# A change to a kernel

A Trainium2 kernel in raw Bass. Each change is traced through the code before it is run; then its result is given, and at the end why.

## The inputs

From the reference program:

~~~python
kernel_name = 'mk_hybrid_d2_jaxref_r4_5d9b63'
~~~

The reference program's inputs, by name, type and shape:

~~~text
L0_attn_a_x: float32 [8, 512, 256]
L0_attn_a_W_q: float32 [256, 256]
L0_attn_a_W_k: float32 [256, 256]
L0_attn_a_W_v: float32 [256, 256]
L0_attn_a_W_o: float32 [256, 256]
L0_attn_a_W_down_kv: float32 [256, 64]
L0_attn_a_W_up_k: float32 [64, 256]
L0_attn_a_W_up_v: float32 [64, 256]
L0_attn_b_Wqkv: float32 [256, 768]
L0_attn_b_Wo: float32 [256, 256]
L0_ffn_Wg: float32 [256, 256]
L0_ffn_bg: float32 [256]
L0_ffn_We: float32 [8, 256, 256]
L0_ffn_be: float32 [8, 256]
L1_attn_a_qkv_w: float32 [768, 256]
L1_attn_a_out_w: float32 [256, 256]
L1_attn_a_out_b: float32 [256]
L1_attn_b_w_dk: float32 [256, 128]
L1_attn_b_b_dk: float32 [128]
L1_attn_b_w_dv: float32 [256, 128]
L1_attn_b_b_dv: float32 [128]
L1_attn_b_w_uk: float32 [128, 256]
L1_attn_b_b_uk: float32 [256]
L1_attn_b_w_uv: float32 [128, 256]
L1_attn_b_b_uv: float32 [256]
L1_attn_b_w_o: float32 [256, 256]
L1_attn_b_b_o: float32 [256]
L1_ffn_Wr: float32 [256, 8]
L1_ffn_W1: float32 [8, 256, 1024]
L1_ffn_W2: float32 [8, 1024, 256]
~~~

## The kernel

This version passes the check below. Parts that the changes do not touch are left out, as marked.

~~~python
from contextlib import ExitStack
import numpy as np
import concourse.bass as bass
from concourse import mybir
F32, BF16, F16 = mybir.dt.float32, mybir.dt.bfloat16, mybir.dt.float16
I32, U32 = mybir.dt.int32, mybir.dt.uint32
ALU, ACT, AX = mybir.AluOpType, mybir.ActivationFunctionType, mybir.AxisListType
P = 128
NB, S, D = 8, 512, 256
H, HD = 16, 16
E = 8
F = 1024
# ... lines 13 to 26 left out
ROW_W, STATS, RSTD_COL, GATE, TOKEN, TOKEN_LAST = D + 8, slice(D, D + 2), D + 2, D + 4, D + 5, D + 6
# ... lines 28 to 33 left out
XPLACES = 3
RANKED = [range(0, 1), range(1, 2), range(2, 4), range(4, 6), range(6, 8)]
def dispatch(pool, g, rows, xe, tiles, scattered, paced_by=None):
# ... lines 37 to 42 left out
def routed_small(nc, g, ins, results):
    X, MV, RSTD, XN, slot, weight = (g[n] for n in ("X", "MV", "RSTD", "XN", "slot", "weight"))
    ident, con, xe, ye = g["ident"], g["con"], g["xe"], g["ye"]
    RING, NQ = 8, NT // 4
    with ExitStack() as ctx:
        def sb(name, shape, dt):
            return ctx.enter_context(nc.sbuf_tensor(f"{g['layer']}_{name}", shape, dt))
        def sem(name):
            return nc.alloc_semaphore(f"{g['layer']}_{name}")
# ... lines 52 to 58 left out
        xnT, lg = sb("xnT", [P, 2, 2, S], F32), sb("lg", [P, 4, 2, D], F32)
# ... lines 60 to 70 left out
        xin, xT = sb("xin", [P, RING, D], F32), sb("xT", [P, 2, 2, P], F32)
# ... lines 72 to 235 left out
            def link(ins_):
                done[0] += 1
                ins_.then_inc(steps, 1)
                dve.wait_ge(steps, done[0])
# ... lines 240 to 285 left out
                link(dve.tensor_tensor(past[:, :, :], con["tiles"].unsqueeze(2).to_broadcast([P, EXPERT_TILES, E]),
                                       blk_inc[:, :].unsqueeze(1).to_broadcast([P, EXPERT_TILES, E]), ALU.is_ge))
# ... lines 288 to 315 left out
class Results:
# ... lines 317 to 321 left out
        self.scaled, self.added, self.stats, self.aggregated = (
            nc.alloc_semaphore(f"{layer}_{n}") for n in ("scaled", "added", "stats", "aggregated"))
# ... lines 324 to 337 left out
    def add(self, dve, q, st):
        g = self.g
        X, XN = g["X"], g["XN"]
# ... lines 341 to 358 left out
def routed_large(nc, g, ins, last_layer):
    X, XN, slot, rows = g["X"], g["XN"], g["slot"], g["rows"]
    token = TOKEN_LAST if last_layer else TOKEN
    to = ins["out"] if last_layer else g["next_rows"]
# ... lines 363 to 366 left out
    QT = CAP // P
    with ExitStack() as ctx:
        def sb(name, shape, dt):
            return ctx.enter_context(nc.sbuf_tensor(f"{g['layer']}x_{name}", shape, dt))
        def sem(name):
            return nc.alloc_semaphore(f"{g['layer']}x_{name}")
# ... lines 373 to 377 left out
        wg, xnT = sb("wg", [P, 2, 32], F32), sb("xnT", [P, 2, 2, S], F32)
# ... lines 379 to 390 left out
            wtop, top2, diag = sb("wtop", [P, 2, 2], F32), sb("top2", [2, 1], F32), sb("diag", [2, 2], F32)
            power, inverse, wscale = sb("power", [P, 2], F32), sb("inverse", [P, 2], F32), sb("wscale", [P, 2, 2], F32)
            ones2 = sb("ones2", [2, P], F32)
        xin, xT = sb("xin", [P, XPLACES, QT, ROW_W], F32), sb("xT", [P, 2, 2, 2, S], F16)
# ... lines 395 to 411 left out
        x_high, h_high, h_taken = sem("x_high"), sem("h_high"), sem("h_taken")
        gates_scaled = sem("gates_scaled")
        w_tops, tops_turned, tops_masked, tops_spread = (sem(n) for n in ("w_tops", "tops_turned", "tops_masked",
                                                                          "tops_spread"))
        scales_ready, w_high, w_scaled = sem("scales_ready"), sem("w_high"), sem("w_scaled")
# ... lines 417 to 499 left out
        def _(pe):
# ... lines 501 to 548 left out
            def turn(j, p):
# ... lines 550 to 557 left out
            PRODUCTS = ((0, 0), (0, 1), (1, 0))
# ... lines 559 to 610 left out
        def _(act):
# ... lines 612 to 634 left out
            def high_part(e, k):
# ... lines 636 to 641 left out
                act.activation(piece(w16[:, p, 0], k), piece(w32[:, p], k), ACT.Copy,
                               scale=wscale[:, p, k // 2:k // 2 + 1]).then_inc(w_high, 1)
            def scaled(e, k):
                p = e % 2
                act.activation(piece(w32[:, p], k), piece(w32[:, p], k), ACT.Copy,
                               scale=wscale[:, p, k // 2:k // 2 + 1]).then_inc(w_scaled, 1)
# ... lines 648 to 667 left out
        def _(dve):
            done = [0]
            def link(ins_):
                done[0] += 1
                ins_.then_inc(steps, 1)
                dve.wait_ge(steps, done[0])
# ... lines 674 to 766 left out
            def weight_tops(e, half):
# ... lines 768 to 771 left out
                dve.tensor_reduce(wtop[:, e % 2, half:half + 1], w32[:, e % 2, half, :], AX.X, ALU.max,
                                  apply_absolute_value=True).then_inc(w_tops, 1)
# ... lines 774 to 778 left out
                dve.tensor_scalar(diag[:, :], g["ident"][0:2, 0:2], top2[:, 0:1], None, ALU.mult).then_inc(tops_masked, 1)
# ... lines 780 to 836 left out
def global_tensors(nc, ctx):
    def sb(name, shape, dt):
        return ctx.enter_context(nc.sbuf_tensor(name, shape, dt))
    rows = sb("X", [P, NT, ROW_W], F32)
    g = {"rows": rows, "X": rows[:, :, 0:D], "MV": rows[:, :, STATS],
         "RSTD": rows[:, :, RSTD_COL:RSTD_COL + 2].rearrange("p t c -> p c t"), "ids": sb("ids", [P, 2 * NT], I32),
         "ident": sb("ident_sb", [P, P], F32), "identb": sb("identb", [P, P], BF16), "eps": sb("eps", [P, 1], F32),
         "before": sb("before", [P, P], BF16), "ones": sb("ones", [P, P], BF16),
         "con_sb": sb("con_sb", [P, CON_WIDTH], F32),
         "blank": sb("blank", [P, ROW_W], F32), "cleared": nc.alloc_semaphore("cleared"),
         "xe": [nc.dram_tensor(f"dispatched{h}", [HALF_SLOTS, D], F32, kind="Internal").ap() for h in range(2)],
         "ye": [nc.dram_tensor(f"results{h}", [HALF_SLOTS, D], F32, kind="Internal").ap() for h in range(2)],
# ... lines 849 to 851 left out
         "next_rows": nc.dram_tensor("next_rows", [T, D + 2], F32, kind="Internal").ap()}
# ... lines 853 to 857 left out
def clears(g):
# ... lines 859 to 863 left out
    for xe in (*g["xe"], g["cap_xe"]):
        tiles = xe.shape[0] // P
# ... lines 866 to 868 left out
def routed_layer(nc, g, ins, capacity, last_layer=False, then=None):
    with ExitStack() as ctx:
        def sb(name, shape, dt):
            return ctx.enter_context(nc.sbuf_tensor(f"{g['layer']}_{name}", shape, dt))
# ... lines 873 to 883 left out
            "tiles": np.arange(EXPERT_TILES),
# ... lines 885 to 891 left out
def prepare(nc, g, w, folded):
# ... lines 893 to 897 left out
    with ExitStack() as ctx:
        X, MV = g["X"], g["MV"]
        before = ctx.enter_context(nc.sbuf_tensor("before_f", [P, P], F32))
# ... lines 901 to 904 left out
        kb = ctx.enter_context(nc.sbuf_tensor("fold_kb", [P, 2], F32))
        vb = ctx.enter_context(nc.sbuf_tensor("fold_vb", [P, 2], F32))
        vbw = ctx.enter_context(nc.sbuf_tensor("fold_vbw", [P, 2, P], F32))
        xb = ctx.enter_context(nc.sbuf_tensor("fold_xb", [P, D], F32))
        psF = ctx.enter_context(nc.psum_tensor("fold_products", [P, 8, S], F32))
        def sem(name):
            return nc.alloc_semaphore(f"fold_{name}")
# ... lines 912 to 1008 left out
            dve.tensor_copy(g["before"][:, :], before[:, :])
def mha_layer(nc, g, ins, decay, scale, project_q, biased, aside=(), results=None):
    X, MV, RSTD = g["X"], g["MV"], g["RSTD"]
    ident, identb = g["ident"], g["identb"]
# ... lines 1013 to 1020 left out
    if decay:
        PV_AT = 3
        USES = [(0, "xT0"), (1, "xT1"), (4, "k0"), (6, "q0"), (8, "mT1"), (9, "OT3"), (12, "aT0"), (14, "k1"), (17, "q1"),
                (18, "aT1"), (22, "OT0"), (24, "mT2"), (26, "v0"), (29, "v1"), (33, "Wo0"), (36, "Wo1"), (38, "OT1"),
                (40, "mT3"), (54, "OT2"), (56, "mT0")]
        BEGIN = {"k0": 2, "q0": 5, "k1": 13, "q1": 16, "v0": 25, "v1": 28, "Wo0": 32, "Wo1": 34}
        ROTATE_AT, MIDDLE_AT = [6, 7, 10, 14, 18, 21, 25, 28], [11, 14, 17, 21, 24, 27, 31, 34]
    elif project_q:
        PV_AT = 2
        USES = [(0, "xT0"), (1, "xT1"), (4, "k0"), (7, "q0"), (8, "mT1"), (9, "OT3"), (12, "k1"), (15, "q1"), (16, "aT0"),
                (17, "aT1"), (21, "OT0"), (24, "mT2"), (27, "v0"), (29, "v1"), (37, "OT1"), (40, "mT3"), (43, "Wo0"),
                (45, "Wo1"), (53, "OT2"), (56, "mT0")]
        BEGIN = {"k0": 3, "q0": 5, "k1": 11, "q1": 13, "v0": 25, "v1": 28, "Wo0": 41, "Wo1": 44}
        ROTATE_AT, MIDDLE_AT = [6, 9, 21, 24], [13, 17, 28, 32]
    else:
        PV_AT = 2
        USES = [(0, "xT0"), (1, "xT1"), (4, "k0"), (7, "OT3"), (8, "mT1"), (12, "k1"), (13, "aT0"), (15, "aT1"),
                (21, "OT0"), (24, "mT2"), (27, "v0"), (29, "v1"), (37, "OT1"), (40, "mT3"), (43, "Wo0"), (45, "Wo1"),
                (53, "OT2"), (56, "mT0")]
        BEGIN = {"k0": 3, "k1": 11, "v0": 25, "v1": 28, "Wo0": 41, "Wo1": 44}
        ROTATE_AT, MIDDLE_AT = [6, 8, 21, 24], [13, 17, 28, 32]
# ... lines 1042 to 1063 left out
    RING = 3 if decay else 4
# ... lines 1065 to 1076 left out
    def emptied(tag, b, name):
        if tag != "mid":
            return use(tag, b, name) // 2 + 1
        return (b - 1) * (len(MID) // 2) + (use(tag, 1, name) // 2 + 1)
# ... lines 1081 to 1083 left out
    with ExitStack() as ctx:
        def sb(name, shape, dt):
            return ctx.enter_context(nc.sbuf_tensor(f"{g['layer']}_{name}", shape, dt))
        def sem(name):
            return nc.alloc_semaphore(f"{g['layer']}_{name}")
        psA = ctx.enter_context(nc.psum_tensor(f"{g['layer']}_scores_q", [P, 3, S], F32))
        psB = ctx.enter_context(nc.psum_tensor(f"{g['layer']}_scores_k", [P, 2, S], F32))
        psO = ctx.enter_context(nc.psum_tensor(f"{g['layer']}_out_heads", [P, S], F32))
        psM = ctx.enter_context(nc.psum_tensor(f"{g['layer']}_work", [P, 2, S], F32))
        wk, wv, wo = (sb(n, [P, 2, D], F32) for n in ("wk", "wv", "wo"))
        wq = sb("wq", [P, 2, D], F32) if project_q else None
        xn, xnT = sb("xn", [P, 4, D], F32), sb("xnT", [P, 2, S], F32)
# ... lines 1096 to 1101 left out
        Vaug = sb("Vaug", [P, 2, 4, H, 32], F32)
# ... lines 1103 to 1122 left out
        loaded_by = {name: sem(f"{name}_loaded") for name, _ in ins["load"]}
        loaded = loaded_by["wk"]
        folded = sem("folded")
        ones_set, ones_spread = sem("ones_set"), sem("ones_spread")
# ... lines 1127 to 1129 left out
        m_ready = sem("work_ready")
# ... lines 1131 to 1146 left out
        tiles = {"wq": wq, "wk": wk, "wv": wv, "wo": wo, "tab": tab}
# ... lines 1148 to 1267 left out
        def _(pe):
            def work(tag, b, nb, name, halves=(0, 1)):
# ... lines 1270 to 1288 left out
                elif kind == "v":
                    for t in halves:
                        for c in range(2):
                            tok = (2 * n + t) * P
# ... lines 1293 to 1307 left out
                elif kind == "Wo":
                    for t in halves:
                        for c in range(2):
                            tok = (2 * n + t) * P
# ... lines 1312 to 1405 left out
        def _(act):
# ... lines 1407 to 1415 left out
            def take(tag, b, nb, name):
                act.wait_ge(m_ready, use(tag, b, name) + 1)
                kind, n, m = name[:-1], int(name[-1]), bank(tag, b, name)
                if kind == "xT":
                    if not project_q and not (isinstance(nb, int) and nb == 0):
                        act.wait_ge(rot_done, nb * 8)
                    ins_ = act.copy(xnT[:, n, :], psM[:, m, :])
                elif kind in "kq":
# ... lines 1424 to 1427 left out
                    if biased:
                        ins_ = act.activation(f[:, slot, :], psM[:, m, :], ACT.Identity, bias=kb[:, n:n + 1])
                    else:
                        ins_ = act.copy(f[:, slot, :], psM[:, m, :])
                elif kind == "v":
                    if nb > 1:
                        act.wait_ge(pv_done, (nb - 1) * 16)
                    ins_ = act.copy(Vaug[:, nb % 2, 2 * n:2 * n + 2, :, 0:16],
                                    psM[:, m, :].rearrange("p (t h d) -> p t h d", t=2, d=16))
                elif kind == "mT":
# ... lines 1438 to 1440 left out
                    ins_ = act.copy(mT[:, :], psM[:, m, :].bitcast(BF16)[0:12, 0:S])
                else:
                    ins_ = act.copy(attnT[:, n, :], psM[:, m, :])
# ... lines 1444 to 1508 left out
        def _(dve):
# ... lines 1510 to 1533 left out
            def rotate(tag, b, nb, j):
                of, src = turned_from(j)
# ... lines 1536 to 1543 left out
            def maxima(nb, grp, a):
# ... lines 1545 to 1554 left out
                else:
                    dve.tensor_reduce(mx[:, grp % 2, qt, h:h + 1], psA[:, A_BANK[k], :], AX.X, ALU.max).then_inc(a_done, 1)
# ... lines 1557 to 1565 left out
            def split_maxima(tag, b, nb, grp):
                n = nb * 4 + grp
                dve.wait_ge(a_done, (n + 1) * NAG)
                if tag != "pre":
                    dve.wait_ge(m_ready, base(tag, b) if grp == 1 else use(tag, b, f"mT{(grp - 1) % 4}") + 1)
# ... lines 1571 to 1573 left out
                dve.scalar_tensor_tensor(mr[:, :, :], flat, -1.0, mp[:, :, 0, :], ALU.mult, ALU.subtract).then_inc(
# ... lines 1575 to 1578 left out
                dve.tensor_tensor(mp[:, :, 2, :], mr[:, :, :], mp[:, :, 1, :], ALU.subtract).then_inc(ms_done, 1)
            def normalise_heads(tag, b, nb, name):
                n, m = use(tag, b, name), bank(tag, b, name)
                grp = int(name[-1])
                dve.wait_ge(m_ready, n + 1)
                ov = psM[:, m, :].rearrange("p (t h e) -> p t h e", t=4, h=4)
                dve.reciprocal(rec[:, grp, :, :], ov[:, :, :, 16]).then_inc(rec_done, 1)
# ... lines 1586 to 1589 left out
            def add_out(tag, b, nb, name):
                j = int(name[-1])
                n, m = use(tag, b, name), bank(tag, b, name)
                dve.wait_ge(m_ready, n + 1)
# ... lines 1594 to 1597 left out
                dve.tensor_tensor(xs, xs, psM[:, m, :].rearrange("p (t d) -> p t d", t=2), ALU.add).then_inc(m_taken[m], 1)
                dve.wait_ge(m_taken[m], apart(dve, emptied(tag, b, name), loaded))
# ... lines 1600 to 1608 left out
            dve.wait_ge(loaded_by["tab"], 16)
# ... lines 1610 to 1627 left out
            if decay:
                dve.wait_ge(loaded_by["corr"], 16)
            if not results:
                dve.wait_ge(m_ready, use("pre", 0, "xT1") + 1)
# ... lines 1632 to 1644 left out
            def body(tag, b, more=True):
                for s in range(64):
# ... lines 1647 to 1649 left out
                    if s == NORMALISE_AT and more:
                        dve.wait_ge(m_ready, use(tag, b, "xT1") + 1)
# ... lines 1652 to 1676 left out
        def _(pool):
            nc.gpsimd.memset(onesrow[:, :], 1.0).then_inc(ones_set, 1)
# ... lines 1679 to 1681 left out
            nc.gpsimd.memset(Vaug[:, :, :, :, 16:32], 1.0).then_inc(ones_set, 1)
            pool.wait_ge(ones_set, 2)
# ... lines 1684 to 1688 left out
            pool.wait_ge(loaded_by["xb" if biased else "tab"], 16)
# ... lines 1690 to 1696 left out
            def body(tag, b):
                for s in range(64):
# ... lines 1699 to 1701 left out
                    if tag != "last":
                        if biased and s == 4:
                            add_bias(b + 1)
                        for j in range(NCH):
                            if ROTATE_AT[j] + SUMS_LATER == s:
# ... lines 1707 to 1716 left out
def mha_pairs(nc, g, ins, project_q, biased, results):
    X, MV, RSTD, ident = g["X"], g["MV"], g["RSTD"], g["ident"]
    FIRST = results.first_batch
    READY = 4 * max(FIRST, 1)
    late_rows, late_results = results.capacity, not results.capacity
    STEPS, NM = 32, 8
# ... lines 1723 to 1731 stand in the diff
    OF_BATCH = {"xT0": 2, "xT1": 2, "k0": 1, "q0": 1, "k1": 1, "q1": 1, "v0": 1, "v1": 1, "Wo0": -1,
                "Wo1": -1, "OT2": 0}
# ... lines 1734 to 1743 stand in the diff
    def begun_at(b, u):
        return [(name, b + OF_BATCH[name]) for name, at in BEGIN.items() if at == u and 0 <= b + OF_BATCH[name] < NB]
    turn = {use: n for n, use in enumerate(FIRST_USES + [x for b in range(NB) for u in range(STEPS) for x in uses_at(b, u)]
                                           + END_USES)}
    def top_of(b, u):
        n = b * STEPS + u + 16
# ... lines 1750 to 1753 left out
    place = {x: i for i, x in enumerate(scores)}
    CHAINS = [(o, c) for c in range(2) for o in "kq"]
    with ExitStack() as ctx:
        def sb(name, shape, dt):
            return ctx.enter_context(nc.sbuf_tensor(f"{g['layer']}_{name}", shape, dt))
        def sem(name):
            return nc.alloc_semaphore(f"{g['layer']}_{name}")
        psS = ctx.enter_context(nc.psum_tensor(f"{g['layer']}_scores", [P, 3, 2, S], F32))
        psO = ctx.enter_context(nc.psum_tensor(f"{g['layer']}_out_heads", [P, S], F32))
        psM = ctx.enter_context(nc.psum_tensor(f"{g['layer']}_work", [P, S], F32))
        wk, wv, wo = (sb(n, [P, 2, D], F32) for n in ("wk", "wv", "wo"))
        wq = sb("wq", [P, 2, D], F32) if project_q else None
        xn, xnT = sb("xn", [P, 4, D], F32), sb("xnT", [P, 2, S], F32)
        f, fc, sh = (sb(n, [P, 2, S], F32) for n in ("f", "fc", "sh"))
        parts = sb("parts", [P, 4, 2, S], F16)
        QS, KS = (sb(n, [P, 2, 2, 4, S], F16) for n in ("QS", "KS"))
        probs = sb("probs", [P, 2, 4, S], F32)
        Vaug = sb("Vaug", [P, 2, 4, H, 32], F32)
        mx = sb("mx", [P, 2, 2, 2, 4], F32)
        mp, mpT = sb("mp", [P, 2, 2, 2, 8], F16), sb("mpT", [P, 2, 32], F16)
        Osb, warm = sb("Osb", [P, 2, S], F32), sb("warm", [P, 1], F32)
        total, rec = sb("total", [P, 32], F32), sb("rec", [P, 32], F32)
        heads, shares = sb("heads", [P, 2, S], F32), sb("shares", [P, 2, S], F32)
        attnT = sb("attnT", [P, 2, S], F32)
        attn, share = sb("attn", [P, 4, P], F32), sb("share", [P, 2, 4, 4], F32)
# ... lines 1779 to 1786 stand in the diff
        scr = nc.dram_tensor(f"{g['layer']}_parts_dram", [NB * 4, 48, 8 * S], F16, kind="Internal").ap()
        headscr = nc.dram_tensor(f"{g['layer']}_heads_dram", [NB * 4, P, S], F32, kind="Internal").ap()
        recscr = nc.dram_tensor(f"{g['layer']}_shares_dram", [NB * 2, 8, S], F32, kind="Internal").ap()
        rowscr = nc.dram_tensor(f"{g['layer']}_tops_dram", [NB * 4, 8, S], F16, kind="Internal").ap()
        loaded_by = {name: sem(f"{name}_loaded") for name, _ in ins["load"]}
        level_set, level_spread, ones_set = sem("level_set"), sem("level_spread"), sem("ones_set")
        root, rstd_done, xn_ready, xbias_done = sem("root"), sem("rstd_done"), sem("xn_ready"), sem("xbias_done")
        steps, tops_ready, tops_turned = sem("steps"), sem("weight_tops"), sem("tops_turned")
        tops_masked, tops_spread, scales_ready = sem("tops_masked"), sem("tops_spread"), sem("scales_ready")
        m_ready, m_taken = sem("work_ready"), sem("work_taken")
# ... lines 1797 to 1801 left out
        rows_written = [sem(f"rows_written{i}") for i in range(2)]
        rows_loaded = [sem(f"rows_loaded{i}") for i in range(4)]
        b_ready, exp_done, pv_done, o_taken = sem("b_ready"), sem("exp_done"), sem("pv_done"), sem("o_taken")
        rec_done, bns_done, agg_done = sem("rec_done"), sem("bns_done"), sem("agg_done")
        heads_written = [sem(f"heads_written{i}") for i in range(2)]
        heads_loaded = [sem(f"heads_loaded{c}") for c in range(2)]
# ... lines 1808 to 1813 stand in the diff
            tiles["kb"], tiles["xb"] = kb, xb
        def rows_of(nb, o, c):
            return scr[(nb * 2 + "kq".index(o)) * 2 + c]
        def emptied(eng, name, nb):
            eng.wait_ge(m_taken, turn[name, nb] + 1)
        def slot_of(kind, n):
# ... lines 1820 to 1839 left out
        def high_part(eng, nb, j):
# ... lines 1841 to 1843 left out
            copy = eng.copy if nb == 0 and j < 2 else eng.tensor_copy
            copy(parts[:, j, 0, :], fc[:, j % 2, :]).then_inc(high_done, 1)
        def low_part(eng, nb, j):
            eng.wait_ge(high_done, nb * 4 + j + 1)
            eng.tensor_tensor(parts[:, j, 1, :], fc[:, j % 2, :], parts[:, j, 0, :], ALU.subtract).then_inc(low_done, 1)
        def turned_from(j):
            o, c = CHAINS[j]
            if project_q or o == "k":
                return f"{o}{c}", f[:, int(o == "q") if project_q else c, :]
            return f"xT{c}", xnT[:, c, :]
        def normalise(eng, nb, t):
# ... lines 1855 to 1859 left out
            for c in range(2):
                half = slice(c * P, (c + 1) * P)
                eng.tensor_scalar(xn[:, t, half].rearrange("p (a y h) -> p h y a", a=8, y=2),
                                  X[:, i, half].rearrange("p (h y a) -> p h y a", y=2, a=8), MV[:, i, 0:1],
                                  RSTD[:, 0, i:i + 1], ALU.subtract, ALU.mult).then_inc(xn_ready, 1)
        block = ctx.enter_context(nc.Block())
        @block.sync
        def _(sp):
            if late_rows:
                results.load(sp, 0)
            for name, src in ins["load"]:
                sp.dma_start(tiles[name][:], src).then_inc(loaded_by[name], 16)
# ... lines 1872 to 1973 left out
        def _(pe):
            def work(name, nb, halves=(0, 1)):
                if turn[name, nb] and 0 in halves:
                    pe.wait_ge(m_taken, turn[name, nb])
                kind, n = name[:-1], int(name[-1])
                if kind == "OT":
                    pe.wait_ge(o_taken, nb * 4 + (n + 1))
                    for t in range(4):
                        last = pe.transpose(psM[:, t * P:(t + 1) * P], Osb[:, n % 2, t * P:(t + 1) * P], ident[:, :])
                elif kind == "aT":
                    for t in range(4):
                        last = pe.transpose(psM[:, t * P:(t + 1) * P], attn[:, t, :], ident[:, :])
                elif kind == "xT":
# ... lines 1987 to 1993 stand in the diff
                else:
                    if kind == "Wo" and 0 in halves:
                        pe.wait_ge(heads_scaled, 2 * nb + 2)
                    src, w = (xnT, wv) if kind == "v" else (attnT, wo)
                    for t in halves:
                        for c in range(2):
                            tok = (2 * n + t) * P
                            last = pe.matmul(psM[:, t * D:(t + 1) * D], src[:, c, tok:tok + P], w[:, c, :],
                                             start=(c == 0), stop=(c == 1))
                if 1 in halves:
                    last.then_inc(m_ready, 1)
# ... lines 2005 to 2027 left out
            def value_sums(b, kk):
                grp, kt = kk // 4, kk % 4
                if kk == 0:
                    emptied(pe, "v1", b)
                if kt == 0 and b * 4 + grp:
                    pe.wait_ge(o_taken, b * 4 + grp)
                pe.wait_ge(exp_done, b * STEPS + 2 * kk + 2)
                for h in range(4):
                    last = pe.matmul(psO[32 * h:32 * h + 32, :], Vaug[:, b % 2, kt, 4 * grp + h, :], probs[:, kk % 2, h, :],
                                     start=(kt == 0), stop=(kt == 3))
# ... lines 2038 to 2048 stand in the diff
                work(name, nb)
            pe.wait_ge(scales_ready, 1)
            pe.wait_ge(loaded_by["wv"], 16)
            for n in range(16):
                max_scores(n)
                for name, nb in BEHIND_TOP.get(n, ()):
                    work(name, nb)
            pe.wait_ge(ones_set, 2)
            pe.wait_ge(level_spread, 32)
            pe.wait_ge(loaded_by["wo"], 16)
            for b in range(NB):
                for u in range(STEPS):
# ... lines 2061 to 2063 left out
                    if u % 2 == PV_AT:
                        if u > PV_AT:
                            value_sums(b, u // 2 - 1)
                        elif b:
# ... lines 2068 to 2070 left out
                    for name, nb in uses_at(b, u):
                        work(name, nb, (1,) if name in BEGIN else (0, 1))
            def last_out(c):
                for j in range(2):
                    for t in range(2):
                        tok = (2 * j + t) * P
                        last = pe.matmul(psS[:, j, t, 0:D], attnT[:, c, tok:tok + P], wo[:, c, :], start=(c == 0), stop=(c == 1))
# ... lines 2078 to 2086 left out
            emptied(pe, "aT1", NB - 1)
            last_out(1)
        @block.scalar
        def _(act):
            def roots(some):
                act.activation(RSTD[:, 1, some], MV[:, some, 1], ACT.Sqrt, bias=g["eps"][:, :]).then_inc(root, 1)
            if late_rows:
                act.wait_ge(results.loaded[0], 16)
            roots(slice(0, READY))
            def take(name, nb):
                act.wait_ge(m_ready, turn[name, nb] + 1)
                kind, n = name[:-1], int(name[-1])
# ... lines 2099 to 2111 stand in the diff
                elif kind == "aT":
                    ins_ = act.copy(attnT[:, n, :], psM[:, :])
# ... lines 2114 to 2121 stand in the diff
                take(name, nb)
            act.wait_ge(scales_ready, 1)
            for j, (o, c) in enumerate(CHAINS):
                if ("kq"[o == "q"] + str(c), 0) in turn:
                    take(f"{o}{c}", 0)
                if j < 2:
                    high_part(act, 0, j)
                if pending:
                    results.scale(act, pending.pop(0))
            for name in ("v0", "v1"):
# ... lines 2132 to 2142 left out
            def take_heads(b, grp):
# ... lines 2144 to 2147 left out
                act.copy(Osb[:, n % 2, :], psO[:, :]).then_inc(o_taken, 1)
            for b in range(NB):
                for u in range(STEPS):
# ... lines 2151 to 2155 left out
                    act.activation(probs[:, kk % 2, 2 * (u % 2):2 * (u % 2) + 2, :], psS[:, slot_of("exp", n), :, :], ACT.Exp,
                                   scale=escale[:, 0:1]).then_inc(exp_done, 1)
                    if u % 8 == PV_AT + 1:
                        if grp:
                            take_heads(b, grp - 1)
                        elif b:
# ... lines 2162 to 2168 left out
        def _(dve):
            done = [0]
            def link(ins_):
                done[0] += 1
                ins_.then_inc(steps, 1)
                dve.wait_ge(steps, done[0])
            def rstds(n, some):
                dve.wait_ge(root, n)
                dve.reciprocal(RSTD[:, 0, some], RSTD[:, 1, some]).then_inc(rstd_done, 1)
                dve.wait_ge(rstd_done, n)
            def scales():
                dve.wait_ge(loaded_by["wk"], 16)
                dve.tensor_reduce(wtop[:, 0:1], wk[:, :, :].rearrange("p c d -> p (c d)"), AX.X, ALU.max,
                                  apply_absolute_value=True).then_inc(tops_ready, 1)
                if project_q:
                    dve.wait_ge(loaded_by["wq"], 16)
                    dve.tensor_reduce(wtop[:, 1:2], wq[:, :, :].rearrange("p c d -> p (c d)"), AX.X, ALU.max,
                                      apply_absolute_value=True).then_inc(tops_ready, 1)
                else:
# ... lines 2188 to 2203 stand in the diff
                link(dve.tensor_tensor(power[:, 0:1], power[:, 0:1], power[:, 1:2], ALU.max))
                link(dve.reciprocal(inverse[:, 0:1], power[:, 0:1]))
                link(dve.tensor_scalar(kqscale[:, 0:1], inverse[:, 0:1], KQ_TOP, None, ALU.mult))
                link(dve.tensor_scalar(kbs[:, :], kb[:, :], kqscale[:, 0:1], None, ALU.mult))
                dve.tensor_scalar(escale[:, :], power[:, 0:1], HD ** -0.5 / (KQ_TOP * RAISE ** 2), None, ALU.mult).then_inc(
                    scales_ready, 1)
            def rotate(nb, j):
                n = nb * 4 + j
                of, src = turned_from(j)
                emptied(dve, of, nb)
# ... lines 2214 to 2216 left out
            def maxima(n):
# ... lines 2218 to 2222 left out
                dve.tensor_reduce(mx[:, grp % 2, :, hp, qt], psS[:, slot_of("top", n), :, :], AX.X, ALU.max).then_inc(a_done, 1)
            def split_maxima(nb, grp):
# ... lines 2225 to 2231 left out
                dve.scalar_tensor_tensor(mp[:, 0, :, 1, :], flat, -1.0 / LEVEL, mp[:, 0, :, 0, :], ALU.mult,
                                         ALU.subtract).then_inc(split_done, 1)
# ... lines 2234 to 2237 left out
            def invert_totals(nb, c):
# ... lines 2239 to 2242 left out
                dve.reciprocal(rec[:, :], total[:, :]).then_inc(rec_done, 1)
            def normalise_heads(nb, grp):
                i = grp - 2
                dve.wait_ge(m_ready, turn[f"OT{grp}", nb] + 1)
                ov = psM[:, :].rearrange("p (t h e) -> p t h e", t=4, h=4)
                dve.reciprocal(share[:, i, :, :], ov[:, :, :, 16]).then_inc(share_done, 1)
# ... lines 2249 to 2259 left out
            def add_out(nb, j):
                dve.wait_ge(m_ready, turn[f"Wo{j}", nb] + 1)
# ... lines 2262 to 2265 left out
                dve.tensor_tensor(xs, xs, psM[:, :].rearrange("p (t d) -> p t d", t=2), ALU.add).then_inc(m_taken, 1)
# ... lines 2267 to 2283 left out
            dve.wait_ge(loaded_by["tab"], 16)
# ... lines 2285 to 2301 left out
            dve.wait_ge(m_ready, turn["xT1", 0] + 1)
# ... lines 2303 to 2308 left out
            for b in range(NB):
                for u in range(STEPS):
                    for name, nb in uses_at(b, u - 1) if u else uses_at(b - 1, STEPS - 1):
                        if name[:2] == "Wo":
                            add_out(nb, int(name[-1]))
                        elif name == "OT2":
# ... lines 2315 to 2317 left out
                    for j in range(2):
                        if b and u == STATS_AT[j]:
                            statistics(b - 1, j)
                        if b and u == STATS_AT[j] + 1:
                            keep_statistics(b - 1, j)
                    if b and u == INVERT_AT[1]:
                        invert_totals(b - 1, 1)
                    if u == INVERT_AT[0]:
# ... lines 2326 to 2328 left out
                    if b + 1 < NB and u in ROTATE_AT:
                        rotate(b + 1, ROTATE_AT.index(u))
            normalise_heads(NB - 1, 3)
            for j in range(2):
                add_last(j)
                statistics(NB - 1, j)
                keep_statistics(NB - 1, j)
# ... lines 2336 to 2342 stand in the diff
            pool.memset(Vaug[:, :, :, :, 16:32], 1.0).then_inc(ones_set, 1)
            pool.wait_ge(loaded_by["tab"], 16)
            if biased:
                pool.wait_ge(loaded_by["xb"], 16)
            for j in (2, 3):
                cosines(pool, 0, j)
                rotary_sum(pool, 0, j)
                high_part(pool, 0, j)
                low_part(pool, 0, j)
            def add_bias(nb):
# ... lines 2353 to 2358 stand in the diff
                pool.wait_ge(shares_loaded[c], 16 * (nb + 1))
# ... lines 2360 to 2365 stand in the diff
            pool.wait_ge(rstd_done, 2)
            for b in range(NB):
                for u in range(STEPS):
                    if b + 2 < NB and u == NORMALISE_AT:
                        pool.wait_ge(m_ready, turn["xT1", b + 1] + 1)
                        for t in range(4):
# ... lines 2372 to 2377 stand in the diff
                        scale_heads(b, 0)
                    if b + 1 < NB and u in ROTATE_AT:
                        j = ROTATE_AT.index(u)
                        cosines(pool, b + 1, j)
                        rotary_sum(pool, b + 1, j)
                        high_part(pool, b + 1, j)
                        low_part(pool, b + 1, j)
def single_head_layer(nc, g, ins, results):
    X, MV, RSTD, ident = g["X"], g["MV"], g["RSTD"], g["ident"]
    scale = 1.0 / D ** 0.5
    WI = 6
    with ExitStack() as ctx:
        def sb(name, shape):
            return ctx.enter_context(nc.sbuf_tensor(f"{g['layer']}_{name}", shape, F32))
        def ps(name, shape):
            return ctx.enter_context(nc.psum_tensor(f"{g['layer']}_{name}", shape, F32))
        def sem(name):
            return nc.alloc_semaphore(f"{g['layer']}_{name}")
        psW, psS = ps("work", [P, 2, S]), ps("scores", [P, 2, S])
        psP, psO = ps("probs_turned", [P, 2, S]), ps("out", [P, 2, S])
        wg, wv, xb, mask = sb("wg", [P, 2, D]), sb("wv", [P, 2, D]), sb("xb", [P, D]), sb("mask", [P, S])
        xn, xnT = sb("xn", [P, 2, 4, D]), sb("xnT", [P, 2, 2, S])
# ... lines 2400 to 2416 left out
        def _(sp):
            for to, src in LOADS:
                sp.dma_start(to[tuple(slice(None) for _ in src.shape)], src).then_inc(loaded, 16)
        @block.tensor
        def _(pe):
# ... lines 2422 to 2451 left out
            def turn(b, qt):
# ... lines 2453 to 2505 left out
        def _(act):
            def roots(tiles):
                act.activation(RSTD[:, 1, tiles], MV[:, tiles, 1], ACT.Sqrt, bias=g["eps"][:, :]).then_inc(root, 1)
            roots(slice(0, READY))
            def take(b, p, i):
                act.wait_ge(w_ready, b * WI + (i + 1))
                src = psW[:, i % 2, :]
                if i < 2:
                    if not (isinstance(b, int) and b < 2) and i == 0:
                        act.wait_ge(s_ready, b * 4 - 4)
                    act.copy(xnT[:, p, i, :], src).then_inc(w_taken, 1)
                elif i < 4:
                    act.copy(tT[:, p, i - 2, :], src).then_inc(w_taken, 1)
                else:
# ... lines 2520 to 2522 left out
                    act.copy(v[:, p, k:k + 2, :].rearrange("p t d -> p (t d)"), src).then_inc(w_taken, 1)
# ... lines 2524 to 2533 left out
            def take_probs(b, qt):
# ... lines 2535 to 2539 left out
                act.copy(pT[:, qt % 2, 0:W], psP[:, qt % 2, 0:W]).then_inc(pT_taken, 1)
# ... lines 2541 to 2713 left out
def layouts(L0_attn_a_x, L0_attn_a_W_q, L0_attn_a_W_k, L0_attn_a_W_v, L0_attn_a_W_o, L0_attn_a_W_down_kv,
# ... lines 2715 to 2718 left out
    tiles = L0_attn_a_x.reshape(NB, 4, P, D).transpose(0, 2, 1, 3)
# ... lines 2720 to 2743 left out
    data = layouts(**{n: np.asarray(a) for n, a in inputs.items()})
# ... lines 2745 to 2753 left out
~~~

## The check

Each version is built for the chip and then run in the instruction-level simulator with its race detector on. The run must end, and the outputs must be finite and agree with the reference within bounds. A version can fail by a data race, a semaphore race, a deadlock, NaN or inf, wrong values, a read of memory that it has not written, or a refusal by the build. The simulator fills memory that was never written with NaN and refuses most reads of bytes that still belong to an earlier tile. The race detector takes semaphore waits and drains, with what follows from them, as order. Queue order serves between TensorE's matmuls and transposes, except in the row-tile case below; on another engine it does not order a compute instruction's write after an earlier compute instruction's read, whatever the distance. It also counts as data races, when nothing orders them, two engines on one PSUM bank and 32-partition quadrant, reads included; two matmuls from different row tiles of one tiling mode into one bank and quadrant; and two Pool instructions in which different Q7 cores both read or both write the same 16 partitions, the cores being counted from each operand's start partition. A wait on an engine's compute instruction covers its earlier compute instructions. Most reads of SBUF or PSUM bytes last written under another tensor's name are refused, padding included.

## Change 1, to the kernel above

~~~diff
--- before.py
+++ after.py
@@ -1723,9 +1723,9 @@
     XN = 4 if project_q else 8
     RAISE = 1.0 if project_q else Q_RAISE
     KQ_TOP = 8.0 if project_q else 4.0 / Q_RAISE
-    USES = [(0, "k0"), (4, "q0"), (8, "k1"), (10, "q1"), (14, "v0"), (18, "v1"), (22, "Wo0"), (26, "Wo1"), (28, "xT0"),
+    USES = [(2, "k0"), (4, "q0"), (8, "k1"), (10, "q1"), (14, "v0"), (18, "v1"), (22, "Wo0"), (26, "Wo1"), (28, "xT0"),
             (28, "OT2"), (30, "xT1")]
-    BEGIN = {"q0": 2, "k1": 6, "v0": 12, "v1": 16, "Wo0": 20, "Wo1": 24}
+    BEGIN = {"k1": 6, "v0": 12, "v1": 16, "Wo0": 20, "Wo1": 24}
     if not project_q:
         USES = [(u, name) for u, name in USES if name[0] != "q"]
         BEGIN = {name: u for name, u in BEGIN.items() if name[0] != "q"}
@@ -1734,10 +1734,13 @@
     FIRST_USES = [("xT0", 0), ("xT1", 0)] + [(n, 0) for n in ("k0", "q0", "k1", "q1", "v0", "v1") if project_q or n[0] != "q"]
     FIRST_USES += [("xT0", 1), ("xT1", 1)]
     END_USES = [(n, NB - 1) for n in ("OT3", "aT1")]
-    ROTATE_AT = [2, 6, 10, 12]
+    ROTATE_AT = [4, 6, 10, 12]
     NORMALISE_AT, PV_AT = 19, 1
     BEHIND_TOP = {2: [("v0", 0)], 5: [("v1", 0)], 10: [("xT0", 1)], 13: [("xT1", 1)]}
-    INVERT_AT, SCALE_AT, STATS_AT = (26, 9), (30, 14), (25, 29)
+    INVERT_AT, SCALE_AT, STATS_AT = (26, 9), (31, 14), (25, 29)
+    W_TOP = 8.0
+    PRODUCTS = [(0, 0), (0, 1), (1, 0)]
+    SPLIT_W = ["k", "q", "v"] if project_q else ["k", "v"]
     def uses_at(b, u):
         return [(name, b + OF_BATCH[name]) for at, name in USES if at == u and 0 <= b + OF_BATCH[name] < NB
                 and (name != "OT2" or b == NB - 1)]
@@ -1779,8 +1782,11 @@
         st, mv, rst = sb("st", [P, 2, 6], F32), sb("mv", [P, 2, 2], F32), sb("rst", [P, 4, 6], F32)
         level = sb("level", [2, S], F16)
         tab = sb("tab", [P, 2, S], F32)
-        wtop, top2, diag = sb("wtop", [P, 2], F32), sb("top2", [2, 1], F32), sb("diag", [2, 2], F32)
-        ones2, power, inverse = sb("ones2", [2, P], F32), sb("power", [P, 2], F32), sb("inverse", [P, 2], F32)
+        wtop, top3, diag = sb("wtop", [P, 3], F32), sb("top3", [3, 1], F32), sb("diag", [3, 3], F32)
+        ones3, power, inverse = sb("ones3", [3, P], F32), sb("power", [P, 3], F32), sb("inverse", [P, 3], F32)
+        vscale, vback, scaled = sb("vscale", [P, 1], F32), sb("vback", [P, 1], F32), sb("scaled", [P, 2, D], F32)
+        wparts = {x: sb(f"w{x}_parts", [P, 2, 2, D], F16) for x in SPLIT_W}
+        xparts = sb("xparts", [P, 2, 2, S], F16)
         kqscale, escale = sb("kqscale", [P, 2], F32), sb("escale", [P, 1], F32)
         if biased:
             kb, kbs, xb = sb("kb", [P, 2], F32), sb("kbs", [P, 2], F32), sb("xb", [P, D], F32)
@@ -1808,6 +1814,8 @@
         total_loaded, rec_written = sem("total_loaded"), sem("rec_written")
         shares_loaded = [sem(f"shares_loaded{c}") for c in range(2)]
         heads_scaled, out_ready, share_done = sem("heads_scaled"), sem("out_ready"), sem("share_done")
+        w_scaled, w_high, w_low = sem("w_scaled"), sem("w_high"), sem("w_low")
+        x_high, x_low = sem("x_high"), sem("x_low")
         last_added = sem("last_added")
         tiles = {"wq": wq, "wk": wk, "wv": wv, "wo": wo, "tab": tab}
         if biased:
@@ -1987,7 +1995,7 @@
                     pe.wait_ge(xn_ready, (nb + 1) * XN)
                     for t in range(4):
                         last = pe.transpose(psM[:, t * P:(t + 1) * P], xn[:, t, n * P:(n + 1) * P], ident[:, :])
-                elif kind in "kq":
+                elif kind in "kq" and nb == 0:
                     w = wk if kind == "k" else wq
                     for c in halves:
                         last = pe.matmul(psM[:, :], w[:, c, n * P:(n + 1) * P], xnT[:, c, :], start=(c == 0), stop=(c == 1))
@@ -2038,11 +2046,11 @@
                 last.then_inc(pv_done, 1)
             for name, nb in FIRST_USES[:2]:
                 work(name, nb)
-            pe.wait_ge(tops_ready, 2)
-            pe.transpose(psO[0:2, 0:P], wtop[:, :], ident[:, :]).then_inc(tops_turned, 1)
+            pe.wait_ge(tops_ready, 3)
+            pe.transpose(psO[0:3, 0:P], wtop[:, :], ident[:, :]).then_inc(tops_turned, 1)
             pe.wait_ge(ones_set, 1)
             pe.wait_ge(tops_masked, 1)
-            pe.matmul(psO[:, P:P + 2], ones2[:, :], diag[:, :], start=True, stop=True).then_inc(tops_spread, 1)
+            pe.matmul(psO[:, P:P + 3], ones3[:, :], diag[:, :], start=True, stop=True).then_inc(tops_spread, 1)
             for name, nb in FIRST_USES[2:-4]:
                 if name in ("k0", "q0"):
                     pe.wait_ge(loaded_by[f"w{name[0]}"], 16)
@@ -2099,13 +2107,18 @@
                 if kind == "xT":
                     if not project_q and nb:
                         act.wait_ge(cos_done, nb * 4)
+                    if nb >= 2:
+                        act.wait_ge(x_low, 2 * (nb - 1))
                     ins_ = act.copy(xnT[:, n, :], psM[:, :])
                 elif kind in "kq":
                     chain = nb * 4 + 2 * n + (kind == "q") - (2 if project_q else 4)
                     if chain >= 0:
                         act.wait_ge(cos_done, chain + 1)
                     if biased:
-                        ins_ = act.activation(f[:, n, :], psM[:, :], ACT.Identity, bias=kbs[:, n:n + 1], scale=kqscale[:, 0:1])
+                        ins_ = act.activation(f[:, n, :], psM[:, :], ACT.Identity, bias=kbs[:, n:n + 1],
+                                              scale=1.0 if nb else kqscale[:, 0:1])
+                    elif nb:
+                        ins_ = act.copy(f[:, "kq".index(kind), :], psM[:, :])
                     else:
                         o = "kq".index(kind)
                         ins_ = act.activation(f[:, o, :], psM[:, :], ACT.Copy, scale=kqscale[:, o:o + 1])
@@ -2114,8 +2127,8 @@
                 else:
                     if nb > 1:
                         act.wait_ge(pv_done, (nb - 1) * 16)
-                    ins_ = act.copy(Vaug[:, nb % 2, 2 * n:2 * n + 2, :, 0:16],
-                                    psM[:, :].rearrange("p (t h d) -> p t h d", t=2, d=16))
+                    to, of = Vaug[:, nb % 2, 2 * n:2 * n + 2, :, 0:16], psM[:, :].rearrange("p (t h d) -> p t h d", t=2, d=16)
+                    ins_ = act.activation(to, of, ACT.Copy, scale=vback[:, 0:1]) if nb else act.copy(to, of)
                 ins_.then_inc(m_taken, 1)
             pending = list(range(FIRST, NB)) if late_results else []
             for name, nb in FIRST_USES[:2]:
@@ -2188,16 +2201,22 @@
                     dve.wait_ge(loaded_by["kb"], 16)
                     link(dve.tensor_reduce(wtop[:, 1:2], kb[:, :], AX.X, ALU.max, apply_absolute_value=True))
                     dve.tensor_scalar(wtop[:, 1:2], wtop[:, 1:2], 2.0 ** -7, None, ALU.mult).then_inc(tops_ready, 1)
+                dve.wait_ge(loaded_by["wv"], 16)
+                dve.tensor_reduce(wtop[:, 2:3], wv[:, :, :].rearrange("p c d -> p (c d)"), AX.X, ALU.max,
+                                  apply_absolute_value=True).then_inc(tops_ready, 1)
                 dve.wait_ge(tops_turned, 1)
-                link(dve.tensor_reduce(top2[:, :], psO[0:2, 0:P], AX.X, ALU.max))
-                link(dve.tensor_scalar(top2[:, :], top2[:, :], 2.0 ** -60, None, ALU.max))
-                link(dve.tensor_scalar(top2[:, :].bitcast(I32), top2[:, :].bitcast(I32), 0x7F800000, None, ALU.bitwise_and))
-                dve.tensor_scalar(diag[:, :], ident[0:2, 0:2], top2[:, 0:1], None, ALU.mult).then_inc(tops_masked, 1)
+                link(dve.tensor_reduce(top3[:, :], psO[0:3, 0:P], AX.X, ALU.max))
+                link(dve.tensor_scalar(top3[:, :], top3[:, :], 2.0 ** -60, None, ALU.max))
+                link(dve.tensor_scalar(top3[:, :].bitcast(I32), top3[:, :].bitcast(I32), 0x7F800000, None, ALU.bitwise_and))
+                dve.tensor_scalar(diag[:, :], ident[0:3, 0:3], top3[:, 0:1], None, ALU.mult).then_inc(tops_masked, 1)
                 dve.wait_ge(tops_spread, 1)
-                link(dve.tensor_copy(power[:, :], psO[:, P:P + 2]))
+                link(dve.tensor_copy(power[:, :], psO[:, P:P + 3]))
+                link(dve.reciprocal(inverse[:, 2:3], power[:, 2:3]))
+                link(dve.tensor_scalar(vscale[:, :], inverse[:, 2:3], W_TOP, None, ALU.mult))
+                link(dve.tensor_scalar(vback[:, :], power[:, 2:3], 1.0 / W_TOP, None, ALU.mult))
                 if project_q:
-                    link(dve.reciprocal(inverse[:, :], power[:, :]))
-                    link(dve.tensor_scalar(kqscale[:, :], inverse[:, :], KQ_TOP, None, ALU.mult))
+                    link(dve.reciprocal(inverse[:, 0:2], power[:, 0:2]))
+                    link(dve.tensor_scalar(kqscale[:, :], inverse[:, 0:2], KQ_TOP, None, ALU.mult))
                     dve.scalar_tensor_tensor(escale[:, :], power[:, 0:1], HD ** -0.5 / KQ_TOP ** 2, power[:, 1:2], ALU.mult,
                                              ALU.mult).then_inc(scales_ready, 1)
                     return
@@ -2336,7 +2355,7 @@
         @block.gpsimd
         def _(pool):
             pool.memset(level[:, :], LEVEL).then_inc(level_set, 1)
-            pool.memset(ones2[:, :], 1.0).then_inc(ones_set, 1)
+            pool.memset(ones3[:, :], 1.0).then_inc(ones_set, 1)
             if late_results:
                 for q in range(FIRST, NB):
                     results.gather(pool, q)
@@ -2353,6 +2372,24 @@
                 pool.wait_ge(xn_ready, (nb + 1) * XN)
                 xs = X[:, nb * 4:nb * 4 + 4, :]
                 pool.tensor_tensor(xs, xs, xb[:, :].unsqueeze(1).to_broadcast([P, 4, D]), ALU.add).then_inc(xbias_done, 1)
+            def split_weights(i):
+                x = SPLIT_W[i]
+                by = vscale[:, 0:1] if x == "v" else kqscale[:, int(x == "q"):int(x == "q") + 1]
+                if i:
+                    pool.wait_ge(w_low, i)
+                pool.tensor_scalar(scaled[:, :, :], tiles[f"w{x}"][:, :, :], by, None, ALU.mult).then_inc(w_scaled, 1)
+                pool.wait_ge(w_scaled, i + 1)
+                pool.tensor_copy(wparts[x][:, :, 0, :], scaled[:, :, :]).then_inc(w_high, 1)
+                pool.wait_ge(w_high, i + 1)
+                pool.tensor_tensor(wparts[x][:, :, 1, :], scaled[:, :, :], wparts[x][:, :, 0, :], ALU.subtract).then_inc(w_low, 1)
+            def split_tokens(nb, c):
+                n = 2 * (nb - 1) + c
+                emptied(pool, f"xT{c}", nb)
+                if nb > 1:
+                    pool.wait_ge(m_ready, turn["v1", nb - 1] + 1)
+                pool.tensor_copy(xparts[:, c, 0, :], xnT[:, c, :]).then_inc(x_high, 1)
+                pool.wait_ge(x_high, n + 1)
+                pool.tensor_tensor(xparts[:, c, 1, :], xnT[:, c, :], xparts[:, c, 0, :], ALU.subtract).then_inc(x_low, 1)
             def scale_heads(nb, c):
                 n = nb * 2 + c
                 pool.wait_ge(heads_loaded[c], 16 * (nb + 1))
@@ -2360,6 +2397,11 @@
                 if nb:
                     pool.wait_ge(m_ready, turn["Wo1", nb - 1] + 1)
                 pool.tensor_tensor(attnT[:, c, :], heads[:, c, :], shares[:, c, :], ALU.mult).then_inc(heads_scaled, 1)
+            pool.wait_ge(scales_ready, 1)
+            for i in range(len(SPLIT_W)):
+                split_weights(i)
+            for c in range(2):
+                split_tokens(1, c)
             if biased:
                 add_bias(0)
                 add_bias(1)
@@ -2372,6 +2414,8 @@
                             normalise(pool, b + 2, t)
                         if biased:
                             add_bias(b + 2)
+                    if b + 2 < NB and u >= 30:
+                        split_tokens(b + 2, u - 30)
                     if b and u == SCALE_AT[1]:
                         scale_heads(b - 1, 1)
                     if u == SCALE_AT[0]:
~~~

### Trace

1. The diff, hunk by hunk.
- 1723: k0 moves from step 0 to step 2. `BEGIN` loses q0 and has k1 at 6.
- 1734: `ROTATE_AT` starts at 4 and `SCALE_AT` becomes (31, 14). `W_TOP`, `PRODUCTS` and `SPLIT_W` are added.
- 1779: `top3`, `diag`, `ones3`, `power` and `inverse` widen to 3. `vscale`, `vback`, `scaled`, `wparts` and `xparts` are new.
- 1808: new semaphores `w_scaled`, `w_high`, `w_low`, `x_high`, `x_low`.
- 1987: the PE branch `elif kind in "kq"` becomes `elif kind in "kq" and nb == 0`.
- 2038: the PE waits for three tops, turns three columns and spreads three.
- 2099, 2114: ACT waits on `x_low`, uses scale 1.0 or a copy for k/q at nb > 0, and scales v by `vback`.
- 2188: DVE forms the third top, `vscale` and `vback`.
- 2336: the memset goes to `ones3`.
- 2353, 2360, 2372: Pool gains `split_weights` and `split_tokens`.

2. New steps in the turn table. `turn` is built from `uses_at`, and the PE loop issues from the same function, so k0 at step 2 stays consistent. Names outside `BEGIN` get halves (0, 1), so k0 and q0 run whole, and each still posts one `m_ready`. q1 was outside `BEGIN` before too. No count drifts.

3. The three tops. Do increments reach 3? DVE posts for wk, then for wq (or the scaled kb column), then for wv after `loaded_by["wv"]`. The PE waits for 3. The transpose writes psO[0:3, 0:128], and the spread matmul writes columns 128 to 130 of the same bank. DVE's reduce of that bank finishes before `tops_masked`, on which the PE waits, and the copy to `power` follows `tops_spread`. `ones3` is [3, P] against `diag` [3, 3], so K = 3 gives a [128, 3] result. The links order inverse, `vscale` and `vback` ahead of `scales_ready`. Sound.

4. Pool `split_weights`. It runs after `scales_ready`, which follows DVE's waits on wk, wq (if used) and wv. Trip 0 scales wk into `scaled`, waits `w_scaled` 1, copies the high part, waits `w_high` 1, and subtracts into the low part. Trip 1 waits `w_low` 1 before overwriting `scaled`. All operands are SBUF and start at partition 0, so each Q7 core keeps its own 16 partitions. Each read of what it has written follows a wait.

5. Pool `split_tokens` and the ACT wait. For nb = 1, n = 0 and 1, so `x_low` reaches 2. ACT's xT take for nb = 2 waits 2*(2-1) = 2, and for nb = 3 waits 4, supplied by `split_tokens(2, c)` at b = 0, u = 30 and 31. The last is nb = 7: ACT waits 12, given by nb = 6 at b = 4. Pool's `split_tokens(2, 0)` needs xT0 of batch 2, which the PE issues at b = 0, u = 28, and xT1 comes at u = 30. Before the loop, `split_tokens(1, c)` needs xT0/xT1 of batch 1, issued behind max_scores 10 and 13; Pool's own chains 2 and 3 of batch 0 stand ahead of it in the queue. No cycle appears in the printed lines.

6. Space. `wparts` adds 2048 bytes per tensor per partition (at most 6144), `scaled` 2048 and `xparts` 4096, about 12 KiB. The full total cannot be formed, as some tensors are left out.

7. Who reads the new parts? `wparts` and `xparts` are written by Pool. No printed matmul reads either, and `PRODUCTS` of `mha_pairs` is unused in every diff line. No PE instruction waits on `w_low` or `x_low`. The hunk at 1987 keeps 7 lines on each side, so no sibling branch was added.

8. Where does k0 of nb = 1 go on the PE? In `work("k0", 1, ...)`, kind is "k". It is not "OT", "aT" or "xT", and `kind in "kq" and nb == 0` is false. It falls to the final `else`:
`src, w = (xnT, wv) if kind == "v" else (attnT, wo)`.
The operands are therefore `attnT` and `wo`. The guard `if kind == "Wo" and 0 in halves` does not hold, so no wait on `heads_scaled` stands before it.

9. When is that? `OF_BATCH["k0"]` is 1, so b = 0, u = 2 gives ("k0", 1), on halves (0, 1). The matmul reads `attnT[:, 0, 0:128]` and three further slices like it.

10. Has `attnT` been written by then? Its printed writers are Pool's `scale_heads` and ACT's "aT" take, and aT1 belongs to the end uses. The first `scale_heads(0, 0)` sits at Pool's b = 0, u = 31, and waits on `heads_loaded[0]` at 16, which comes from head outputs of batch 0. Those come out of `value_sums(0, kk)`, issued on the PE from u = 3 on, after k0 at u = 2. So on every schedule these reads precede any write of `attnT` in this layer.

11. What do the bytes hold? Either they were never written, hence NaN, or they were last written under another tensor's name in an earlier stage, a read which is refused. `wo` is not the problem, since `pe.wait_ge(loaded_by["wo"], 16)` precedes the loop.

12. Is there a race on `attnT` instead? Pool's first write follows the chain of ACT copies after later PE matmuls, and a wait on a later PE instruction covers the earlier k0 read. That early read is ordered before the write, so the lack of a writer is what shows first.

13. Later damage. For nb ≥ 1, v still multiplies unscaled `xnT` by `wv`, yet ACT multiplies by `vback`, and k/q would have no `kqscale`. Even with finite data, values would be wrong.

14. Weighing. The certain and earliest fault is the PE's read of `attnT` at b = 0, u = 2, before any write to it under its name. Wrong v values come behind it. The forecast is an unwritten (or foreign) read.

Verdict before the run: it reads memory that it has not written, or goes out of bounds (chance of passing: 2 in 100).

### Result

The version read memory that it had not written, or went out of bounds.

~~~text
RuntimeError: Attempt to read data for sbuf tensor rope_attnT (id: 131) accessed memory that's potentially conflicting with
  - decay_Osb (line 1086, 
~~~

## Trying a fix

Steps 8 to 11 found it. The refused `rope_attnT` (id 131) is the operand that the final `else` hands to `("k0", 1)`; `decay_Osb`, made at line 1086, is the earlier tensor on its bytes. The rest is cut. Step 7's missing readers and step 13's wrong `v` share this cause.

~~~diff
--- before.py
+++ after.py
@@ -1996,4 +1996,19 @@
                     for t in range(4):
                         last = pe.transpose(psM[:, t * P:(t + 1) * P], xn[:, t, n * P:(n + 1) * P], ident[:, :])
+                elif kind in "kqv" and nb:
+                    pe.wait_ge(w_low, SPLIT_W.index(kind) + 1)
+                    pe.wait_ge(x_low, 2 * nb)
+                    w = wparts[kind]
+                    for half in halves:
+                        for i in range(2 * len(PRODUCTS)):
+                            wp, xp = PRODUCTS[i % len(PRODUCTS)]
+                            if kind == "v":
+                                c, tok = i // len(PRODUCTS), (2 * n + half) * P
+                                last = pe.matmul(psM[:, half * D:(half + 1) * D], xparts[:, c, xp, tok:tok + P],
+                                                 w[:, c, wp, :], start=(i == 0), stop=(i == 2 * len(PRODUCTS) - 1))
+                            elif i < len(PRODUCTS):
+                                last = pe.matmul(psM[:, :], w[:, half, wp, n * P:(n + 1) * P], xparts[:, half, xp, :],
+                                                 start=(half == 0 and i == 0),
+                                                 stop=(half == 1 and i == len(PRODUCTS) - 1))
                 elif kind in "kq" and nb == 0:
                     w = wk if kind == "k" else wq
~~~

Later k, q and v now read Pool's F16 parts, matching ACT's scales, and no longer reach `attnT` early. `x_low` at `2 * nb` covers both halves c of `xnT`; the next batch's increments follow `v1`, so neither the count nor reuse of `xparts` races. Pool finishes those splits before `scale_heads(b, 0)`, so no cycle shows. Accuracy of three products and the left-out ACT and DVE lines remain the risk. No tensor is added, so space is unchanged. Chance of passing: 83 in 100.

The patched version passed the check.

The run confirms that the patch cures the fault and that the widened tops, splits and scales agree within bounds; it was not run on a chip. It gives up nothing of the change. One reading in the forecast is off. "k, q and v … no longer reach `attnT`": v took `(xnT, wv)`, never `attnT`. The `w_low` wait is spare, since Pool's `split_tokens` follows its weight splits.

## Why change 1 failed

The rule comes from the check: most reads of bytes last written under another tensor's name are refused, this one among them. Before the change, `elif kind in "kq"` took k and q of every batch, so the final `else` served only v and Wo, and Wo's wait on `heads_scaled` stood ahead of its read of `attnT`.

A chip would give wrong values too (not run): the code would form keys from stale bytes and `wo`, hence wrong scores.

The trace in hindsight. The forecast was right. Step 8 decided it by following kind "k" with nb = 1 to the final `else`; steps 9 and 10 placed the read at u = 2, before `value_sums` at u = 3 and `scale_heads` at u = 31. Step 11 left two cases open, unwritten or foreign bytes; the message settles foreign. Step 13's second fault is real in the code, and the patched version does not have it. Step 6 rests on left-out tensors for its total; its 12 KiB recounts as 6144 + 2048 + 4096 bytes. Step 5's "No cycle appears" covers printed lines only.

To carry over. When a change narrows a branch condition in a dispatch by name, follow each excluded case to the branch that now takes it, and check that its operands are written, under that name, before the first such use. New tensors that no printed instruction reads are a sign to look.
